# A change to a kernel

A Trainium2 kernel in Tile. Each change is traced through the code before it is run; then its result is given, and at the end why.

## The inputs

The reference program's inputs, by name, type and shape:

~~~text
x: float32 [16, 128, 256]
ctx_512: float32 [16, 128, 128]
itok_BxS2xS_0_7: int32 [16, 128, 128]
L0_attn_W_Q: float32 [16, 256, 64]
L0_attn_b_Q: float32 [16, 64]
L0_attn_W_K: float32 [16, 256, 64]
L0_attn_b_K: float32 [16, 64]
L0_attn_W_V: float32 [16, 256, 64]
L0_attn_b_V: float32 [16, 64]
L0_attn_W_O: float32 [16, 64, 256]
L0_attn_b_O: float32 [256]
L0_xattn_proj_in: float32 [8, 512, 256]
L0_xattn_proj_out: float32 [8, 256, 512]
L0_ffn_router_w: float32 [256, 16]
L0_ffn_wg_r: float32 [16, 256, 64]
L0_ffn_wu_r: float32 [16, 256, 64]
L0_ffn_wd_r: float32 [16, 64, 256]
L0_ffn_wg_s: float32 [2, 256, 128]
L0_ffn_wu_s: float32 [2, 256, 128]
L0_ffn_wd_s: float32 [2, 128, 256]
L1_attn_Wqkv: float32 [256, 768]
L1_attn_Wproj: float32 [256, 256]
L1_attn_bproj: float32 [256]
L1_xattn_Wq: float32 [256, 256]
L1_xattn_bq: float32 [256]
L1_xattn_Wk: float32 [128, 256]
L1_xattn_bk: float32 [256]
L1_xattn_Wv: float32 [128, 256]
L1_xattn_bv: float32 [256]
L1_xattn_Wo: float32 [256, 256]
L1_xattn_bo: float32 [256]
L1_ffn_gate_w: float32 [8, 256]
L1_ffn_gate_b: float32 [8]
L1_ffn_rms_w: float32 [8]
L1_ffn_w1: float32 [8, 256, 512]
L1_ffn_b1: float32 [8, 512]
L1_ffn_w2: float32 [8, 512, 256]
L1_ffn_b2: float32 [8, 256]
~~~

## The kernel

This version passes the check below.

~~~python
from contextlib import ExitStack
import concourse.bass as bass
import concourse.tile as tile
from concourse import mybir
from concourse.masks import make_identity
from concourse._compat import with_exitstack
F32 = mybir.dt.float32
I32 = mybir.dt.int32
AF = mybir.ActivationFunctionType
ALU = mybir.AluOpType
AX = mybir.AxisListType
P = 128
D = 256
KC = D // P
NB = 16
GB = 4
NG = NB // GB
T = GB * P
NH = 16
LAG = 2
EPS = 1e-5
EPS_RMS = 2.0 ** -23
@with_exitstack
def kernel_body(ctx: ExitStack, tc: tile.TileContext, a: dict, out: bass.AP):
    nc = tc.nc
    cp = ctx.enter_context(tc.tile_pool(name="const", bufs=1))
    wp = ctx.enter_context(tc.tile_pool(name="weights", bufs=9))
    xp = ctx.enter_context(tc.tile_pool(name="acts", bufs=5))
    p2 = ctx.enter_context(tc.tile_pool(name="p2", bufs=2))
    p3 = ctx.enter_context(tc.tile_pool(name="p3", bufs=3))
    p4 = ctx.enter_context(tc.tile_pool(name="p4", bufs=4))
    sp = ctx.enter_context(tc.tile_pool(name="small", bufs=4))
    ps = ctx.enter_context(tc.tile_pool(name="psum", bufs=2, space=bass.MemoryType.PSUM))
    def bank(tag):
        return ps.tile([P, T], F32, tag=tag, name=f"ps{tag}")
    def weight(name):
        return wp.tile([P, 2048], F32, tag="w8", name=name)
    def load_x(g):
        x = xp.tile([P, GB, D], F32, tag="x", name="x")
        nc.sync.dma_start(
            out=x, in_=a["x"][g * GB:(g + 1) * GB].rearrange("b p d -> p b d")
        )
        return x
    def load_w(name, *parts):
        w = weight(name)
        views, at = [], 0
        for part in parts:
            p_, r, c = part.shape
            v = w[:, at:at + r * c].rearrange("p (r c) -> p r c", r=r)
            nc.sync.dma_start(out=v, in_=part)
            views.append(v)
            at += r * c
        return views if len(views) > 1 else views[0]
    xs = [load_x(0)]
    wq0 = load_w("wq0", a["L0_attn_W_Q"])
    wk0 = load_w("wk0", a["L0_attn_W_K"])
    wv0 = load_w("wv0", a["L0_attn_W_V"])
    xs += [load_x(g) for g in range(1, NG)]
    wo0 = load_w("wo0", a["L0_attn_W_O"])
    def load_expert0(e):
        return load_w(f"we0_{e}", a["L0_xattn_proj_in"][e], a["L0_xattn_proj_out"][e])
    def load_expert1(e):
        return load_w(f"we1_{e}", a["L1_ffn_w1"][e], a["L1_ffn_w2"][e])
    ident = cp.tile([P, P], F32, tag="ident", name="ident")
    make_identity(nc, ident)
    ones = cp.tile([P, P], F32, tag="ones", name="ones")
    nc.gpsimd.memset(ones, 1.0)
    mhalf = cp.tile([P, GB], F32, tag="mhalf", name="mhalf")
    nc.gpsimd.memset(mhalf, -0.5)
    def keep_where(t, pattern, base, mult, fill):
        nc.gpsimd.affine_select(
            out=t, in_=t, pattern=pattern, compare_op=ALU.is_ge,
            fill=fill, base=base, channel_multiplier=mult,
        )
    def masks(name, fill, width):
        got = []
        for kind, kept, other in (("m", 1.0, 0.0), ("a", 0.0, fill)):
            t = cp.tile([P, P], F32, tag=name + kind, name=name + kind)
            nc.gpsimd.memset(t, kept)
            if width is None:
                keep_where(t, [[-1, P]], 0, 1, other)
            else:
                keep_where(t, [[-1, P]], width, 1, other)
                keep_where(t, [[1, P]], width, -1, other)
            got.append(t)
        return got
    causal = masks("causal", -100000.0, None)
    band = masks("band", -1000000000.0, 8)
    half = cp.tile([P, 2], F32, tag="half", name="half")
    nc.gpsimd.memset(half, 1.0)
    keep_where(half, [[-64, 2]], 0, 1, 0.0)
    keep_where(half, [[64, 2]], 63, -1, 0.0)
    hm = cp.tile([P, 8], F32, tag="hm", name="hm")
    nc.gpsimd.memset(hm, 1.0)
    keep_where(hm, [[-16, 8]], 0, 1, 0.0)
    keep_where(hm, [[16, 8]], 15, -1, 0.0)
    order = cp.tile([P, GB, 16], F32, tag="order", name="order")
    nc.gpsimd.iota(
        order, pattern=[[0, GB], [1, 16]], base=-16, channel_multiplier=0,
        allow_small_or_imprecise_dtypes=True,
    )
    def const(name, shape, src):
        t = cp.tile(shape, F32, tag=name, name=name)
        nc.gpsimd.dma_start(out=t, in_=src)
        return t
    def row(name):
        n = a[name].shape[1]
        return const("r_" + name, [1, n], a[name])
    def spread(name):
        n = a[name].shape[1]
        return const("b_" + name, [P, n], a[name].to_broadcast([P, n]))
    bq0 = const("bq0", [P, 8], a["L0_attn_b_Q"])
    bk0 = const("bk0", [P, 8], a["L0_attn_b_K"])
    bk0h = cp.tile([P, 2, 8], F32, tag="bk0h", name="bk0h")
    for h in range(2):
        nc.vector.tensor_scalar(bk0h[:, h, :], bk0, half[:, h:h + 1], None, ALU.mult)
    bv0 = spread("L0_attn_b_V")
    bo0 = row("L0_attn_b_O")
    ctxs = cp.tile([P, NB, P], F32, tag="ctx", name="ctx")
    nc.gpsimd.dma_start(out=ctxs, in_=a["ctx_512"].rearrange("b k s -> k b s"))
    rw = const("rw", [P, KC, 16], a["L0_ffn_router_w"])
    bp1 = row("L1_attn_bproj")
    bq1 = const("bq1", [P, KC], a["L1_xattn_bq"])
    bk1 = const("bk1", [P, KC], a["L1_xattn_bk"])
    bv1 = spread("L1_xattn_bv")
    bo1 = row("L1_xattn_bo")
    gw = const("gw", [P, KC, 8], a["L1_ffn_gate_w"])
    gb = row("L1_ffn_gate_b")
    rms = spread("L1_ffn_rms_w")
    b1 = const("b1", [P, 32], a["L1_ffn_b1"])
    b2 = const("b2", [8, D], a["L1_ffn_b2"])
    def transposed(x):
        xT = xp.tile([P, KC, T], F32, tag="xT", name="xT")
        for c in range(KC):
            pt = bank("D")
            for b in range(GB):
                nc.tensor.transpose(
                    pt[:, b * P:(b + 1) * P], x[:, b, c * P:(c + 1) * P], ident
                )
            if c == 0:
                nc.vector.tensor_copy(xT[:, c, :], pt)
            else:
                nc.scalar.copy(xT[:, c, :], pt)
        return xT
    class Norm:
        def __init__(self):
            self.r = xp.tile([P, GB, D], F32, tag="x", name="xn")
            self.mv = sp.tile([P, GB, 2], F32, tag="mv", name="mv")
        def add(self, b, x, y, scale=None):
            r = self.r[:, b, :]
            if scale is None:
                nc.vector.tensor_tensor(r, y, x[:, b, :], ALU.add)
            else:
                nc.vector.scalar_tensor_tensor(
                    out=r, in0=y, scalar=scale, in1=x[:, b, :],
                    op0=ALU.mult, op1=ALU.add,
                )
            st = sp.tile([P, 6], F32, tag="st", name="st")
            nc.vector.bn_stats(st, r)
            nc.vector.bn_aggr(self.mv[:, b, :], st)
        def done(self):
            ve = sp.tile([P, GB], F32, tag="ve", name="ve")
            nc.vector.tensor_scalar(ve, self.mv[:, :, 1], EPS, None, ALU.add)
            rstd = sp.tile([P, GB], F32, tag="rstd", name="rstd")
            nc.gpsimd.tensor_tensor(rstd, ve, mhalf, ALU.pow)
            for b in range(GB):
                nc.vector.tensor_scalar(
                    self.r[:, b, :], self.r[:, b, :],
                    self.mv[:, b, 0:1], rstd[:, b:b + 1], ALU.subtract, ALU.mult,
                )
            return self.r
    def project(pt, w, cols, xT):
        for c in range(KC):
            nc.tensor.matmul(
                pt, lhsT=w[:, c, cols], rhs=xT[:, c, :], start=c == 0, stop=c == KC - 1
            )
    def softmax(s, mask):
        if mask is not None:
            sm = p3.tile([P, 4, P], F32, tag="s", name="sm")
            wide = [m.unsqueeze(1).to_broadcast([P, 4, P]) for m in mask]
            nc.vector.tensor_tensor(sm, s, wide[0], ALU.mult)
            nc.gpsimd.tensor_tensor(sm, sm, wide[1], ALU.add)
            s = sm
        nmax = sp.tile([P, 4], F32, tag="nmax", name="nmax")
        nc.vector.tensor_reduce(nmax, s, AX.X, ALU.max, negate=True)
        e = p3.tile([P, 4, P], F32, tag="p", name="e")
        total = sp.tile([P, 4], F32, tag="total", name="total")
        for h in range(4):
            nc.scalar.activation(
                e[:, h, :], s[:, h, :], AF.Exp, bias=nmax[:, h:h + 1],
                accum_out=total[:, h:h + 1],
            )
        inv = sp.tile([P, 4], F32, tag="inv", name="inv")
        nc.vector.reciprocal(inv, total)
        return e, inv
    def attend(z, e, inv, v):
        width = z.shape[2]
        pt = bank("B").rearrange("p (h q) -> p h q", h=4)
        for h in range(4):
            nc.tensor.transpose(pt[:, h, :], e[:, h, :], ident)
        eT = p3.tile([P, 4, P], F32, tag="pt", name="eT")
        nc.scalar.copy(eT, pt)
        n = 4 * width
        pz = bank("D")[:, :n]
        for h in range(4):
            cols = slice(h * width, (h + 1) * width)
            nc.tensor.matmul(pz[:, cols], lhsT=eT[:, h, :], rhs=v[:, cols], start=True, stop=True)
        nc.vector.tensor_tensor(
            z, pz.rearrange("p (h e) -> p h e", h=4),
            inv.unsqueeze(2).to_broadcast([P, 4, width]), ALU.mult,
        )
    def turned(zT, z):
        pt = bank("D")[:, :D].rearrange("p (c q) -> p c q", c=2)
        for c in range(2):
            nc.tensor.transpose(pt[:, c, :], z[:, c * P:(c + 1) * P], ident)
        nc.scalar.copy(zT, pt)
    def pipelined(first, second, units):
        ahead = []
        for u in units:
            ahead.append((u, first(u)))
            if len(ahead) > LAG:
                u0, got = ahead.pop(0)
                second(u0, got)
        for u0, got in ahead:
            second(u0, got)
    def attention0(x, xT):
        norm = Norm()
        qkv = {}
        zT = [None] * 4
        def project_quad(j):
            qT = p2.tile([P, 2, T], F32, tag="qT", name="qT")
            kT = p2.tile([P, 2, 2, T], F32, tag="kT", name="kT")
            v = p2.tile([P, GB, D], F32, tag="v", name="v")
            for i in range(2):
                c = 2 * j + i
                cols = slice(c * P, (c + 1) * P)
                pq = bank("C")
                project(pq, wq0, cols, xT)
                nc.vector.tensor_scalar(
                    qT[:, i, :], pq, bq0[:, c:c + 1], 0.125, ALU.add, ALU.mult
                )
                pk = bank("C")
                project(pk, wk0, cols, xT)
                for h in range(2):
                    nc.scalar.activation(
                        kT[:, i, h, :], pk, AF.Identity,
                        bias=bk0h[:, h, c:c + 1], scale=half[:, h:h + 1],
                    )
            cols = slice(j * D, (j + 1) * D)
            for b in range(0, GB, 2):
                pv = bank("C").rearrange("p (b f) -> p b f", b=2)
                for i in range(2):
                    for c in range(KC):
                        nc.tensor.matmul(
                            pv[:, i, :], lhsT=xT[:, c, (b + i) * P:(b + i + 1) * P],
                            rhs=wv0[:, c, cols], start=c == 0, stop=c == KC - 1,
                        )
                nc.vector.tensor_tensor(
                    v[:, b:b + 2, :], pv,
                    bv0[:, cols].unsqueeze(1).to_broadcast([P, 2, D]), ALU.add,
                )
            qkv[j] = qT, kT, v
        def scores(u):
            j, b = u
            if b == 0:
                project_quad(j)
            qT, kT, _ = qkv[j]
            s = bank("A").rearrange("p (h k) -> p h k", h=4)
            at = slice(b * P, (b + 1) * P)
            for i in range(2):
                nc.tensor.matmul(
                    s[:, 2 * i:2 * i + 2, :], lhsT=qT[:, i, at], rhs=kT[:, i, :, at],
                    start=True, stop=True,
                )
            return softmax(s, causal)
        def values(u, got):
            j, b = u
            z = p2.tile([P, D], F32, tag="z", name="z")
            attend(z.rearrange("p (h e) -> p h e", h=4), *got, qkv[j][2][:, b, :])
            if b == 0:
                zT[j] = p4.tile([P, 2, T], F32, tag="big", name="zT")
            turned(zT[j][:, :, b * P:(b + 1) * P], z)
            if j == 3:
                po = bank("C")[:, :D]
                nc.tensor.matmul(po, lhsT=ones[0:1, :], rhs=bo0, start=True, stop=False)
                for c in range(8):
                    nc.tensor.matmul(
                        po, lhsT=zT[c // 2][:, c % 2, b * P:(b + 1) * P], rhs=wo0[:, c, :],
                        start=False, stop=c == 7,
                    )
                norm.add(b, x, po)
        pipelined(scores, values, [(j, b) for j in range(4) for b in range(GB)])
        return norm.done()
    def attention16(x, qT, kT, v, wo, bo, mask):
        norm = Norm()
        zs = {}
        blocks = {}
        def scores(u):
            b, j = u
            at = slice(b * P, (b + 1) * P)
            if j % 2 == 0:
                kb = p4.tile([P, 8, P], F32, tag="big", name="kb")
                nc.gpsimd.tensor_tensor(
                    kb, kT[:, j // 2, at].unsqueeze(1).to_broadcast([P, 8, P]),
                    hm.unsqueeze(2).to_broadcast([P, 8, P]), ALU.mult,
                )
                blocks[b, j // 2] = kb
            kb = blocks[b, j // 2]
            s = bank("A")
            nc.tensor.matmul(
                s, lhsT=qT[:, j // 2, at],
                rhs=kb[:, (j % 2) * 4:(j % 2) * 4 + 4, :].rearrange("p h k -> p (h k)"),
                start=True, stop=True,
            )
            return softmax(s.rearrange("p (h k) -> p h k", h=4), mask)
        def values(u, got):
            b, j = u
            if j == 0:
                zs[b] = p2.tile([P, D], F32, tag="z", name="z")
            cols = slice(j * 64, (j + 1) * 64)
            attend(zs[b][:, cols].rearrange("p (h e) -> p h e", h=4), *got, v[:, b, cols])
            if j == 3:
                zT = p3.tile([P, 2, P], F32, tag="pt", name="zT16")
                turned(zT, zs[b])
                po = bank("C")[:, :D]
                nc.tensor.matmul(po, lhsT=ones[0:1, :], rhs=bo, start=True, stop=False)
                for c in range(KC):
                    nc.tensor.matmul(
                        po, lhsT=zT[:, c, :], rhs=wo[:, c, :], start=False, stop=c == KC - 1
                    )
                norm.add(b, x, po)
        pipelined(scores, values, [(b, j) for b in range(GB) for j in range(4)])
        return norm.done()
    def queries16(xT, w, bias):
        qT = p2.tile([P, KC, T], F32, tag="qT", name="qT")
        for c in range(KC):
            pq = bank("C")
            project(pq, w, slice(c * P, (c + 1) * P), xT)
            if bias is None:
                nc.vector.tensor_scalar(qT[:, c, :], pq, 0.25, None, ALU.mult)
            else:
                nc.vector.tensor_scalar(
                    qT[:, c, :], pq, bias[:, c:c + 1], 0.25, ALU.add, ALU.mult
                )
        return qT
    def attention1(x, xT):
        wqkv, wo = w_attn1
        qT = queries16(xT, wqkv, None)
        kT = p2.tile([P, KC, T], F32, tag="kT", name="kT")
        for c in range(KC):
            pk = bank("C")
            project(pk, wqkv, slice(D + c * P, D + (c + 1) * P), xT)
            nc.scalar.copy(kT[:, c, :], pk)
        v = p2.tile([P, GB, D], F32, tag="v", name="v")
        for b in range(0, GB, 2):
            pv = bank("C").rearrange("p (b f) -> p b f", b=2)
            for i in range(2):
                for c in range(KC):
                    nc.tensor.matmul(
                        pv[:, i, :], lhsT=xT[:, c, (b + i) * P:(b + i + 1) * P],
                        rhs=wqkv[:, c, 2 * D:3 * D], start=c == 0, stop=c == KC - 1,
                    )
            nc.scalar.copy(v[:, b:b + 2, :], pv)
        return attention16(x, qT, kT, v, wo, bp1, band)
    def cross1(x, xT, g):
        wq, wk, wv, wo = w_cross1
        qT = queries16(xT, wq, bq1)
        pc = bank("D")
        for b in range(GB):
            nc.tensor.transpose(pc[:, b * P:(b + 1) * P], ctxs[:, g * GB + b, :], ident)
        cT = p3.tile([P, T], F32, tag="s", name="cT")
        nc.vector.tensor_copy(cT, pc)
        kT = p2.tile([P, KC, T], F32, tag="kT", name="kT")
        for c in range(KC):
            pk = bank("C")
            nc.tensor.matmul(
                pk, lhsT=wk[:, 0, c * P:(c + 1) * P], rhs=cT, start=True, stop=True
            )
            nc.scalar.activation(kT[:, c, :], pk, AF.Identity, bias=bk1[:, c:c + 1])
        v = p2.tile([P, GB, D], F32, tag="v", name="v")
        for b in range(0, GB, 2):
            pv = bank("C").rearrange("p (b f) -> p b f", b=2)
            for i in range(2):
                nc.tensor.matmul(
                    pv[:, i, :], lhsT=cT[:, (b + i) * P:(b + i + 1) * P], rhs=wv[:, 0, :],
                    start=True, stop=True,
                )
            nc.vector.tensor_tensor(
                v[:, b:b + 2, :], pv, bv1.unsqueeze(1).to_broadcast([P, 2, D]), ALU.add
            )
        return attention16(x, qT, kT, v, wo, bo1, None)
    def accumulate(hidden, down, n, start=None):
        acc = [bank(t)[:, :D] for t in "AABB"]
        if start is not None:
            for b in range(GB):
                start(acc[b])
        held = hidden(0)
        for i in range(n):
            ahead = hidden(i + 1) if i + 1 < n else None
            for b in range(GB):
                nc.tensor.matmul(
                    acc[b], lhsT=held[:, b * P:(b + 1) * P], rhs=down(i),
                    start=i == 0 and start is None, stop=i == n - 1,
                )
            held = ahead
        return acc
    def ensemble0(x, xT, g):
        it = p2.tile([P, GB, P], I32, tag="v", name="it")
        nc.sync.dma_start(
            out=it, in_=a["itok_BxS2xS_0_7"][g * GB:(g + 1) * GB].rearrange("b k s -> k b s")
        )
        cx = ctxs[:, g * GB:(g + 1) * GB, :].rearrange("p b s -> p (b s)")
        gates = {}
        def gate(e):
            chose = p3.tile([P, T], F32, tag="s", name="chose")
            nc.vector.scalar_tensor_tensor(
                out=chose, in0=it.rearrange("p b s -> p (b s)"), scalar=float(e), in1=cx,
                op0=ALU.is_equal, op1=ALU.mult,
            )
            pg = bank("D")
            nc.tensor.matmul(pg, lhsT=ones, rhs=chose, start=True, stop=True)
            gt = p3.tile([P, T], F32, tag="p", name="gt")
            nc.scalar.copy(gt, pg)
            return gt
        def hidden(i):
            e, c = divmod(i, 4)
            if i == 0:
                gates[0] = gate(0)
            if c == 1 and e < 7:
                gates[e + 1] = gate(e + 1)
            ph = bank("C")
            project(ph, w_exp0[e][0], slice(c * P, (c + 1) * P), xT)
            hT = p3.tile([P, T], F32, tag="pt", name="hT")
            nc.vector.scalar_tensor_tensor(
                out=hT, in0=ph, scalar=0.0, in1=gates[e], op0=ALU.max, op1=ALU.mult
            )
            return hT
        acc = accumulate(hidden, lambda i: w_exp0[i // 4][1][:, i % 4, :], 32)
        norm = Norm()
        for b in range(GB):
            norm.add(b, x, acc[b])
        return norm.done()
    def small(tag, n=16):
        return p2.tile([P, GB, n], F32, tag=tag, name=tag)
    def narrow(tag):
        return p2.tile([P, GB], F32, tag=tag, name=tag)
    def wide(t, n):
        return t.unsqueeze(2).to_broadcast([P, GB, n])
    def spreader():
        sel = p4.tile([16, 1024], F32, tag="big", name="sel")
        nc.gpsimd.memset(sel, 1.0)
        keep_where(sel, [[1, 1024]], 0, -64, 0.0)
        keep_where(sel, [[-1, 1024]], 63, 64, 0.0)
        return sel
    def route(xT):
        pl = bank("D")[:, :GB * 16].rearrange("p (b e) -> p b e", b=GB)
        for b in range(GB):
            for c in range(KC):
                nc.tensor.matmul(
                    pl[:, b, :], lhsT=xT[:, c, b * P:(b + 1) * P], rhs=rw[:, c, :],
                    start=c == 0, stop=c == KC - 1,
                )
        nm = narrow("r_nm")
        nc.vector.tensor_reduce(nm, pl, AX.X, ALU.max, negate=True)
        pr = small("r_p")
        nc.vector.tensor_tensor(pr, pl, wide(nm, 16), ALU.add)
        nc.scalar.activation(pr, pr, AF.Exp)
        tot = narrow("r_t")
        nc.vector.tensor_reduce(tot, pr, AX.X, ALU.add)
        nc.vector.reciprocal(tot, tot)
        nc.vector.tensor_tensor(pr, pr, wide(tot, 16), ALU.mult)
        def best(p, k):
            m = narrow(f"r_m{k}")
            nc.vector.tensor_reduce(m, p, AX.X, ALU.max)
            at = small(f"r_at{k}")
            nc.vector.tensor_tensor(at, p, wide(m, 16), ALU.is_equal)
            nc.vector.tensor_tensor(at, at, order, ALU.mult)
            first = narrow(f"r_f{k}")
            nc.vector.tensor_reduce(first, at, AX.X, ALU.min)
            one = small(f"r_o{k}")
            nc.vector.tensor_tensor(one, at, wide(first, 16), ALU.is_equal)
            return m, one
        m1, o1 = best(pr, 1)
        rest = small("r_rest")
        nc.vector.scalar_tensor_tensor(
            out=rest, in0=o1, scalar=-2.0, in1=pr, op0=ALU.mult, op1=ALU.add
        )
        m2, o2 = best(rest, 2)
        den = narrow("r_den")
        nc.vector.tensor_tensor(den, m1, m2, ALU.add)
        nc.vector.tensor_scalar(den, den, 1e-9, None, ALU.add)
        nc.vector.reciprocal(den, den)
        for m, o in ((m1, o1), (m2, o2)):
            nc.vector.tensor_tensor(m, m, den, ALU.mult)
            nc.vector.tensor_tensor(o, o, wide(m, 16), ALU.mult)
        nc.vector.tensor_tensor(o1, o1, o2, ALU.add)
        pt = bank("D")[0:16, :]
        for b in range(GB):
            nc.tensor.transpose(pt[:, b * P:(b + 1) * P], o1[:, b, :], ident)
        comb = p2.tile([16, T], F32, tag="qT", name="comb")
        nc.vector.tensor_copy(comb, pt)
        return comb
    def experts0(x, xT):
        wgr, wur, wdr = w_ffn0
        wgs, wus, wds = w_shared0
        comb = route(xT)
        def hidden(i):
            shared = i < 2
            j = i if shared else i - 2
            cols = slice(j * P, (j + 1) * P)
            pg = bank("C")
            project(pg, wgs if shared else wgr, cols, xT)
            pu = bank("D")
            project(pu, wus if shared else wur, cols, xT)
            sg = p3.tile([P, T], F32, tag="s", name="sg")
            nc.scalar.activation(sg, pg, AF.Silu)
            hT = p3.tile([P, T], F32, tag="pt", name="hT")
            if shared:
                nc.vector.tensor_tensor(hT, sg, pu, ALU.mult)
            else:
                pc = bank("C")
                nc.tensor.matmul(pc, lhsT=sel[:, cols], rhs=comb, start=True, stop=True)
                gu = p3.tile([P, T], F32, tag="p", name="gu")
                nc.vector.tensor_tensor(gu, sg, pu, ALU.mult)
                nc.vector.tensor_tensor(hT, gu, pc, ALU.mult)
            return hT
        acc = accumulate(hidden, lambda i: wds[:, i, :] if i < 2 else wdr[:, i - 2, :], 10)
        norm = Norm()
        for b in range(GB):
            norm.add(b, x, acc[b])
        return norm.done()
    def gate1(xT):
        pl = bank("D")[:, :GB * 8].rearrange("p (b e) -> p b e", b=GB)
        for b in range(GB):
            nc.tensor.matmul(pl[:, b, :], lhsT=ones[0:1, :], rhs=gb, start=True, stop=False)
            for c in range(KC):
                nc.tensor.matmul(
                    pl[:, b, :], lhsT=xT[:, c, b * P:(b + 1) * P], rhs=gw[:, c, :],
                    start=False, stop=c == KC - 1,
                )
        lo = small("g_l", 8)
        nc.vector.tensor_copy(lo, pl)
        sq = small("g_s", 8)
        nc.vector.tensor_tensor(sq, lo, lo, ALU.mult)
        ms = narrow("g_ms")
        nc.vector.tensor_reduce(ms, sq, AX.X, ALU.add)
        nc.vector.tensor_scalar(ms, ms, 0.125, EPS_RMS, ALU.mult, ALU.add)
        rs = narrow("g_rs")
        nc.gpsimd.tensor_tensor(rs, ms, mhalf, ALU.pow)
        nc.vector.tensor_tensor(lo, lo, wide(rs, 8), ALU.mult)
        nc.vector.tensor_tensor(
            lo, lo, rms.unsqueeze(1).to_broadcast([P, GB, 8]), ALU.mult
        )
        nm = narrow("g_nm")
        nc.vector.tensor_reduce(nm, lo, AX.X, ALU.max, negate=True)
        nc.vector.tensor_tensor(lo, lo, wide(nm, 8), ALU.add)
        nc.scalar.activation(lo, lo, AF.Exp, scale=2.0)
        g = narrow("g_g")
        nc.vector.tensor_reduce(g, lo, AX.X, ALU.add)
        nc.vector.reciprocal(g, g)
        den = narrow("g_d")
        nc.vector.tensor_scalar(den, g, 1e-6, None, ALU.add)
        nc.vector.reciprocal(den, den)
        nc.vector.tensor_tensor(g, g, den, ALU.mult)
        return g
    def experts1(x, xT):
        ng = gate1(xT)
        def hidden(i):
            e, c = divmod(i, 4)
            ph = bank("C")
            project(ph, w_exp1[e][0], slice(c * P, (c + 1) * P), xT)
            hT = p3.tile([P, T], F32, tag="pt", name="hT")
            nc.scalar.activation(hT, ph, AF.Gelu, bias=b1[:, i:i + 1])
            return hT
        def biases(acc):
            nc.tensor.matmul(acc, lhsT=ones[0:8, :], rhs=b2, start=True, stop=False)
        acc = accumulate(hidden, lambda i: w_exp1[i // 4][1][:, i % 4, :], 32, biases)
        norm = Norm()
        for b in range(GB):
            norm.add(b, x, acc[b], ng[:, b:b + 1])
        return norm.done()
    def layer(f, xs, xTs, last=False):
        ys, yTs = [], []
        for g in range(NG):
            y = f(xs[g], xTs[g], g)
            ys.append(y)
            if last:
                nc.sync.dma_start(
                    out=out[g * GB:(g + 1) * GB].rearrange("b p d -> p b d"), in_=y
                )
            else:
                yTs.append(transposed(y))
        return ys, yTs
    w_exp0 = [load_expert0(e) for e in range(5)]
    xTs = [transposed(x) for x in xs]
    xs, xTs = layer(lambda x, xT, g: attention0(x, xT), xs, xTs)
    w_exp0 += [load_expert0(e) for e in range(5, 8)]
    w_ffn0 = [load_w("wgr", a["L0_ffn_wg_r"])]
    xs, xTs = layer(ensemble0, xs, xTs)
    w_ffn0 += [load_w("wur", a["L0_ffn_wu_r"]), load_w("wdr", a["L0_ffn_wd_r"])]
    w_shared0 = load_w("ws", a["L0_ffn_wg_s"], a["L0_ffn_wu_s"], a["L0_ffn_wd_s"])
    w_attn1 = load_w("wa1", a["L1_attn_Wqkv"], a["L1_attn_Wproj"])
    w_cross1 = load_w(
        "wx1", a["L1_xattn_Wq"], a["L1_xattn_Wk"], a["L1_xattn_Wv"], a["L1_xattn_Wo"]
    )
    w_exp1 = [load_expert1(e) for e in range(3)]
    sel = spreader()
    xs, xTs = layer(lambda x, xT, g: experts0(x, xT), xs, xTs)
    w_exp1 += [load_expert1(e) for e in range(3, 7)]
    xs, xTs = layer(lambda x, xT, g: attention1(x, xT), xs, xTs)
    w_exp1.append(load_expert1(7))
    xs, xTs = layer(cross1, xs, xTs)
    layer(lambda x, xT, g: experts1(x, xT), xs, xTs, last=True)
def _layouts(inputs):
    import numpy as np
    v = {k: np.asarray(t) for k, t in inputs.items()}
    def chunks(w):
        *lead, k, n = w.shape
        w = w.reshape(*lead, k // P, P, n)
        return np.swapaxes(w, -3, -2)
    def heads(w):
        return np.transpose(w, (1, 0, 2)).reshape(w.shape[1], -1)
    o = {k: v[k] for k in ("x", "ctx_512", "itok_BxS2xS_0_7")}
    for k in ("W_Q", "W_K", "W_V"):
        o[f"L0_attn_{k}"] = chunks(heads(v[f"L0_attn_{k}"]))
    o["L0_attn_W_O"] = chunks(v["L0_attn_W_O"].reshape(-1, D))
    for k in ("b_Q", "b_K"):
        o[f"L0_attn_{k}"] = v[f"L0_attn_{k}"].reshape(8, P).T
    o["L0_attn_b_V"] = v["L0_attn_b_V"].reshape(1, -1)
    o["L0_attn_b_O"] = v["L0_attn_b_O"].reshape(1, -1)
    for k in ("proj_in", "proj_out"):
        o[f"L0_xattn_{k}"] = chunks(np.swapaxes(v[f"L0_xattn_{k}"], 1, 2))
    o["L0_ffn_router_w"] = chunks(v["L0_ffn_router_w"])
    for k in ("wg_r", "wu_r", "wg_s", "wu_s"):
        o[f"L0_ffn_{k}"] = chunks(heads(v[f"L0_ffn_{k}"]))
    for k in ("wd_r", "wd_s"):
        o[f"L0_ffn_{k}"] = chunks(v[f"L0_ffn_{k}"].reshape(-1, D))
    o["L1_attn_Wqkv"] = chunks(v["L1_attn_Wqkv"])
    o["L1_attn_Wproj"] = chunks(v["L1_attn_Wproj"])
    o["L1_attn_bproj"] = v["L1_attn_bproj"].reshape(1, -1)
    for k in ("Wq", "Wk", "Wv"):
        o[f"L1_xattn_{k}"] = chunks(v[f"L1_xattn_{k}"])
    o["L1_xattn_Wo"] = chunks(v["L1_xattn_Wo"])
    for k in ("bq", "bk"):
        o[f"L1_xattn_{k}"] = v[f"L1_xattn_{k}"].reshape(KC, P).T
    for k in ("bv", "bo"):
        o[f"L1_xattn_{k}"] = v[f"L1_xattn_{k}"].reshape(1, -1)
    o["L1_ffn_gate_w"] = chunks(v["L1_ffn_gate_w"].T)
    for k in ("gate_b", "rms_w"):
        o[f"L1_ffn_{k}"] = v[f"L1_ffn_{k}"].reshape(1, -1)
    for k in ("w1", "w2"):
        o[f"L1_ffn_{k}"] = chunks(v[f"L1_ffn_{k}"])
    o["L1_ffn_b1"] = v["L1_ffn_b1"].reshape(32, P).T
    o["L1_ffn_b2"] = v["L1_ffn_b2"]
    return {k: np.ascontiguousarray(t) for k, t in o.items()}
def kernel(**inputs):
    import concourse.bacc as _bacc
    from concourse.bass_utils import run_bass_kernel_spmd as _run
    nc = _bacc.Bacc("TRN2", target_bir_lowering=False, num_devices=1)
    arrays, args = {}, {}
    for name, t in _layouts(inputs).items():
        arrays[f"in_{name}"] = t
        args[name] = nc.dram_tensor(
            f"in_{name}", t.shape, mybir.dt.from_np(t.dtype), kind="ExternalInput"
        ).ap()
    out = nc.dram_tensor("out_0", (NB, P, D), F32, kind="ExternalOutput").ap()
    with tile.TileContext(nc) as tc:
        kernel_body(tc, args, out)
    r = _run(nc, [arrays], core_ids=[0])
    return r.results[0]["out_0"]
~~~

## The check

Each version is built for the chip and then run in the instruction-level simulator with its race detector on. The run must end, and the outputs must be finite and agree with the reference within bounds. A version can fail by a data race, a semaphore race, a deadlock, NaN or inf, wrong values, a read of memory that it has not written, or a refusal by the build. The simulator fills memory that was never written with NaN and refuses most reads of bytes that still belong to an earlier tile. Tile gives a tile its slot at its first write; tiles of one tag take their slots in the order in which the code first writes them, while other ready work may be reordered; a deadlock over slots is found when the kernel is built. The race detector takes semaphore waits and drains, with what follows from them, as order. Queue order serves between TensorE's matmuls and transposes, except in the row-tile case below; on another engine it does not order a compute instruction's write after an earlier compute instruction's read, whatever the distance. It also counts as data races, when nothing orders them, two engines on one PSUM bank and 32-partition quadrant, reads included; two matmuls from different row tiles of one tiling mode into one bank and quadrant; and two Pool instructions in which different Q7 cores both read or both write the same 16 partitions, the cores being counted from each operand's start partition. A wait on an engine's compute instruction covers its earlier compute instructions. Most reads of SBUF or PSUM bytes last written under another tensor's name are refused, padding included.

## Change 1, to the kernel above

~~~diff
--- before.py
+++ after.py
@@ -24,25 +24,23 @@
 def kernel_body(ctx: ExitStack, tc: tile.TileContext, a: dict, out: bass.AP):
     nc = tc.nc
     cp = ctx.enter_context(tc.tile_pool(name="const", bufs=1))
-    wp = ctx.enter_context(tc.tile_pool(name="weights", bufs=9))
+    wp = ctx.enter_context(tc.tile_pool(name="weights", bufs=3))
     xp = ctx.enter_context(tc.tile_pool(name="acts", bufs=5))
     p2 = ctx.enter_context(tc.tile_pool(name="p2", bufs=2))
     p3 = ctx.enter_context(tc.tile_pool(name="p3", bufs=3))
-    p4 = ctx.enter_context(tc.tile_pool(name="p4", bufs=4))
+    p4 = ctx.enter_context(tc.tile_pool(name="p4", bufs=3))
     sp = ctx.enter_context(tc.tile_pool(name="small", bufs=4))
     ps = ctx.enter_context(tc.tile_pool(name="psum", bufs=2, space=bass.MemoryType.PSUM))
     def bank(tag):
         return ps.tile([P, T], F32, tag=tag, name=f"ps{tag}")
-    def weight(name):
-        return wp.tile([P, 2048], F32, tag="w8", name=name)
     def load_x(g):
         x = xp.tile([P, GB, D], F32, tag="x", name="x")
         nc.sync.dma_start(
             out=x, in_=a["x"][g * GB:(g + 1) * GB].rearrange("b p d -> p b d")
         )
         return x
-    def load_w(name, *parts):
-        w = weight(name)
+    def load_w(pool, name, *parts):
+        w = pool.tile([P, 2048], F32, tag=pool.name, name=name)
         views, at = [], 0
         for part in parts:
             p_, r, c = part.shape
@@ -51,16 +49,20 @@
             views.append(v)
             at += r * c
         return views if len(views) > 1 else views[0]
+    first = ExitStack()
+    f1 = first.enter_context(tc.tile_pool(name="first1", bufs=4))
+    f3 = first.enter_context(tc.tile_pool(name="first3", bufs=1))
+    f2 = first.enter_context(tc.tile_pool(name="first2", bufs=2))
     xs = [load_x(0)]
-    wq0 = load_w("wq0", a["L0_attn_W_Q"])
-    wk0 = load_w("wk0", a["L0_attn_W_K"])
-    wv0 = load_w("wv0", a["L0_attn_W_V"])
+    wq0 = load_w(f1, "wq0", a["L0_attn_W_Q"])
+    wk0 = load_w(f1, "wk0", a["L0_attn_W_K"])
+    wv0 = load_w(f1, "wv0", a["L0_attn_W_V"])
     xs += [load_x(g) for g in range(1, NG)]
-    wo0 = load_w("wo0", a["L0_attn_W_O"])
+    wo0 = load_w(f1, "wo0", a["L0_attn_W_O"])
     def load_expert0(e):
-        return load_w(f"we0_{e}", a["L0_xattn_proj_in"][e], a["L0_xattn_proj_out"][e])
+        return load_w(wp, f"we0_{e}", a["L0_xattn_proj_in"][e], a["L0_xattn_proj_out"][e])
     def load_expert1(e):
-        return load_w(f"we1_{e}", a["L1_ffn_w1"][e], a["L1_ffn_w2"][e])
+        return load_w(wp, f"we1_{e}", a["L1_ffn_w1"][e], a["L1_ffn_w2"][e])
     ident = cp.tile([P, P], F32, tag="ident", name="ident")
     make_identity(nc, ident)
     ones = cp.tile([P, P], F32, tag="ones", name="ones")
@@ -99,23 +101,23 @@
         order, pattern=[[0, GB], [1, 16]], base=-16, channel_multiplier=0,
         allow_small_or_imprecise_dtypes=True,
     )
-    def const(name, shape, src):
-        t = cp.tile(shape, F32, tag=name, name=name)
+    def const(name, shape, src, pool=None):
+        t = (pool or cp).tile(shape, F32, tag=name, name=name)
         nc.gpsimd.dma_start(out=t, in_=src)
         return t
-    def row(name):
+    def row(name, pool=None):
         n = a[name].shape[1]
-        return const("r_" + name, [1, n], a[name])
-    def spread(name):
+        return const("r_" + name, [1, n], a[name], pool)
+    def spread(name, pool=None):
         n = a[name].shape[1]
-        return const("b_" + name, [P, n], a[name].to_broadcast([P, n]))
+        return const("b_" + name, [P, n], a[name].to_broadcast([P, n]), pool)
     bq0 = const("bq0", [P, 8], a["L0_attn_b_Q"])
     bk0 = const("bk0", [P, 8], a["L0_attn_b_K"])
     bk0h = cp.tile([P, 2, 8], F32, tag="bk0h", name="bk0h")
     for h in range(2):
         nc.vector.tensor_scalar(bk0h[:, h, :], bk0, half[:, h:h + 1], None, ALU.mult)
-    bv0 = spread("L0_attn_b_V")
-    bo0 = row("L0_attn_b_O")
+    bv0 = spread("L0_attn_b_V", f3)
+    bo0 = row("L0_attn_b_O", f3)
     ctxs = cp.tile([P, NB, P], F32, tag="ctx", name="ctx")
     nc.gpsimd.dma_start(out=ctxs, in_=a["ctx_512"].rearrange("b k s -> k b s"))
     rw = const("rw", [P, KC, 16], a["L0_ffn_router_w"])
@@ -132,7 +134,7 @@
     def transposed(x):
         xT = xp.tile([P, KC, T], F32, tag="xT", name="xT")
         for c in range(KC):
-            pt = bank("D")
+            pt = bank("O")
             for b in range(GB):
                 nc.tensor.transpose(
                     pt[:, b * P:(b + 1) * P], x[:, b, c * P:(c + 1) * P], ident
@@ -195,13 +197,13 @@
         return e, inv
     def attend(z, e, inv, v):
         width = z.shape[2]
-        pt = bank("B").rearrange("p (h q) -> p h q", h=4)
+        pt = bank("O").rearrange("p (h q) -> p h q", h=4)
         for h in range(4):
             nc.tensor.transpose(pt[:, h, :], e[:, h, :], ident)
         eT = p3.tile([P, 4, P], F32, tag="pt", name="eT")
         nc.scalar.copy(eT, pt)
         n = 4 * width
-        pz = bank("D")[:, :n]
+        pz = bank("O")[:, :n]
         for h in range(4):
             cols = slice(h * width, (h + 1) * width)
             nc.tensor.matmul(pz[:, cols], lhsT=eT[:, h, :], rhs=v[:, cols], start=True, stop=True)
@@ -210,7 +212,7 @@
             inv.unsqueeze(2).to_broadcast([P, 4, width]), ALU.mult,
         )
     def turned(zT, z):
-        pt = bank("D")[:, :D].rearrange("p (c q) -> p c q", c=2)
+        pt = bank("O")[:, :D].rearrange("p (c q) -> p c q", c=2)
         for c in range(2):
             nc.tensor.transpose(pt[:, c, :], z[:, c * P:(c + 1) * P], ident)
         nc.scalar.copy(zT, pt)
@@ -229,17 +231,17 @@
         zT = [None] * 4
         def project_quad(j):
             qT = p2.tile([P, 2, T], F32, tag="qT", name="qT")
-            kT = p2.tile([P, 2, 2, T], F32, tag="kT", name="kT")
+            kT = f2.tile([P, 2, 2, T], F32, tag="kT", name="kT")
             v = p2.tile([P, GB, D], F32, tag="v", name="v")
             for i in range(2):
                 c = 2 * j + i
                 cols = slice(c * P, (c + 1) * P)
-                pq = bank("C")
+                pq = bank("O")
                 project(pq, wq0, cols, xT)
                 nc.vector.tensor_scalar(
                     qT[:, i, :], pq, bq0[:, c:c + 1], 0.125, ALU.add, ALU.mult
                 )
-                pk = bank("C")
+                pk = bank("O")
                 project(pk, wk0, cols, xT)
                 for h in range(2):
                     nc.scalar.activation(
@@ -248,7 +250,7 @@
                     )
             cols = slice(j * D, (j + 1) * D)
             for b in range(0, GB, 2):
-                pv = bank("C").rearrange("p (b f) -> p b f", b=2)
+                pv = bank("O").rearrange("p (b f) -> p b f", b=2)
                 for i in range(2):
                     for c in range(KC):
                         nc.tensor.matmul(
@@ -265,7 +267,7 @@
             if b == 0:
                 project_quad(j)
             qT, kT, _ = qkv[j]
-            s = bank("A").rearrange("p (h k) -> p h k", h=4)
+            s = bank("S").rearrange("p (h k) -> p h k", h=4)
             at = slice(b * P, (b + 1) * P)
             for i in range(2):
                 nc.tensor.matmul(
@@ -281,7 +283,7 @@
                 zT[j] = p4.tile([P, 2, T], F32, tag="big", name="zT")
             turned(zT[j][:, :, b * P:(b + 1) * P], z)
             if j == 3:
-                po = bank("C")[:, :D]
+                po = bank("O")[:, :D]
                 nc.tensor.matmul(po, lhsT=ones[0:1, :], rhs=bo0, start=True, stop=False)
                 for c in range(8):
                     nc.tensor.matmul(
@@ -306,7 +308,7 @@
                 )
                 blocks[b, j // 2] = kb
             kb = blocks[b, j // 2]
-            s = bank("A")
+            s = bank("S")
             nc.tensor.matmul(
                 s, lhsT=qT[:, j // 2, at],
                 rhs=kb[:, (j % 2) * 4:(j % 2) * 4 + 4, :].rearrange("p h k -> p (h k)"),
@@ -322,7 +324,7 @@
             if j == 3:
                 zT = p3.tile([P, 2, P], F32, tag="pt", name="zT16")
                 turned(zT, zs[b])
-                po = bank("C")[:, :D]
+                po = bank("O")[:, :D]
                 nc.tensor.matmul(po, lhsT=ones[0:1, :], rhs=bo, start=True, stop=False)
                 for c in range(KC):
                     nc.tensor.matmul(
@@ -334,7 +336,7 @@
     def queries16(xT, w, bias):
         qT = p2.tile([P, KC, T], F32, tag="qT", name="qT")
         for c in range(KC):
-            pq = bank("C")
+            pq = bank("O")
             project(pq, w, slice(c * P, (c + 1) * P), xT)
             if bias is None:
                 nc.vector.tensor_scalar(qT[:, c, :], pq, 0.25, None, ALU.mult)
@@ -346,14 +348,14 @@
     def attention1(x, xT):
         wqkv, wo = w_attn1
         qT = queries16(xT, wqkv, None)
-        kT = p2.tile([P, KC, T], F32, tag="kT", name="kT")
+        kT = later["p2"].tile([P, KC, T], F32, tag="kT16", name="kT")
         for c in range(KC):
-            pk = bank("C")
+            pk = bank("O")
             project(pk, wqkv, slice(D + c * P, D + (c + 1) * P), xT)
             nc.scalar.copy(kT[:, c, :], pk)
         v = p2.tile([P, GB, D], F32, tag="v", name="v")
         for b in range(0, GB, 2):
-            pv = bank("C").rearrange("p (b f) -> p b f", b=2)
+            pv = bank("O").rearrange("p (b f) -> p b f", b=2)
             for i in range(2):
                 for c in range(KC):
                     nc.tensor.matmul(
@@ -365,21 +367,21 @@
     def cross1(x, xT, g):
         wq, wk, wv, wo = w_cross1
         qT = queries16(xT, wq, bq1)
-        pc = bank("D")
+        pc = bank("O")
         for b in range(GB):
             nc.tensor.transpose(pc[:, b * P:(b + 1) * P], ctxs[:, g * GB + b, :], ident)
         cT = p3.tile([P, T], F32, tag="s", name="cT")
         nc.vector.tensor_copy(cT, pc)
-        kT = p2.tile([P, KC, T], F32, tag="kT", name="kT")
+        kT = later["p2"].tile([P, KC, T], F32, tag="kT16", name="kT")
         for c in range(KC):
-            pk = bank("C")
+            pk = bank("O")
             nc.tensor.matmul(
                 pk, lhsT=wk[:, 0, c * P:(c + 1) * P], rhs=cT, start=True, stop=True
             )
             nc.scalar.activation(kT[:, c, :], pk, AF.Identity, bias=bk1[:, c:c + 1])
         v = p2.tile([P, GB, D], F32, tag="v", name="v")
         for b in range(0, GB, 2):
-            pv = bank("C").rearrange("p (b f) -> p b f", b=2)
+            pv = bank("O").rearrange("p (b f) -> p b f", b=2)
             for i in range(2):
                 nc.tensor.matmul(
                     pv[:, i, :], lhsT=cT[:, (b + i) * P:(b + i + 1) * P], rhs=wv[:, 0, :],
@@ -390,47 +392,54 @@
             )
         return attention16(x, qT, kT, v, wo, bo1, None)
     def accumulate(hidden, down, n, start=None):
-        acc = [bank(t)[:, :D] for t in "AABB"]
+        sums = [bank("M").rearrange("p (b d) -> p b d", b=2) for _ in range(2)]
+        acc = [sums[b // 2][:, b % 2, :] for b in range(GB)]
         if start is not None:
-            for b in range(GB):
-                start(acc[b])
+            for t in sums:
+                start(t)
         held = hidden(0)
         for i in range(n):
             ahead = hidden(i + 1) if i + 1 < n else None
             for b in range(GB):
-                nc.tensor.matmul(
+                got = nc.tensor.matmul(
                     acc[b], lhsT=held[:, b * P:(b + 1) * P], rhs=down(i),
-                    start=i == 0 and start is None, stop=i == n - 1,
-                )
+                    start=i == 0 and start is None and b % 2 == 0, stop=i == n - 1,
+                    skip_group_check=True,
+                )
+                if i == 0 and start is None:
+                    tc.keep_in_program_order(got)
             held = ahead
         return acc
     def ensemble0(x, xT, g):
-        it = p2.tile([P, GB, P], I32, tag="v", name="it")
+        it = f2.tile([P, GB, P], I32, tag="it", name="it")
         nc.sync.dma_start(
             out=it, in_=a["itok_BxS2xS_0_7"][g * GB:(g + 1) * GB].rearrange("b k s -> k b s")
         )
         cx = ctxs[:, g * GB:(g + 1) * GB, :].rearrange("p b s -> p (b s)")
         gates = {}
+        w_exp0 = {}
         def gate(e):
-            chose = p3.tile([P, T], F32, tag="s", name="chose")
+            chose = f2.tile([P, T], F32, tag="chose", name="chose")
             nc.vector.scalar_tensor_tensor(
                 out=chose, in0=it.rearrange("p b s -> p (b s)"), scalar=float(e), in1=cx,
                 op0=ALU.is_equal, op1=ALU.mult,
             )
-            pg = bank("D")
+            pg = bank("H")
             nc.tensor.matmul(pg, lhsT=ones, rhs=chose, start=True, stop=True)
-            gt = p3.tile([P, T], F32, tag="p", name="gt")
+            gt = f2.tile([P, T], F32, tag="gt", name="gt")
             nc.scalar.copy(gt, pg)
             return gt
         def hidden(i):
             e, c = divmod(i, 4)
+            if c == 0:
+                w_exp0[e] = load_expert0(e)
             if i == 0:
                 gates[0] = gate(0)
             if c == 1 and e < 7:
                 gates[e + 1] = gate(e + 1)
-            ph = bank("C")
+            ph = bank("H")
             project(ph, w_exp0[e][0], slice(c * P, (c + 1) * P), xT)
-            hT = p3.tile([P, T], F32, tag="pt", name="hT")
+            hT = p3.tile([P, T], F32, tag="hT", name="hT")
             nc.vector.scalar_tensor_tensor(
                 out=hT, in0=ph, scalar=0.0, in1=gates[e], op0=ALU.max, op1=ALU.mult
             )
@@ -447,13 +456,13 @@
     def wide(t, n):
         return t.unsqueeze(2).to_broadcast([P, GB, n])
     def spreader():
-        sel = p4.tile([16, 1024], F32, tag="big", name="sel")
+        sel = later["p1"].tile([16, 1024], F32, tag="sel", name="sel")
         nc.gpsimd.memset(sel, 1.0)
         keep_where(sel, [[1, 1024]], 0, -64, 0.0)
         keep_where(sel, [[-1, 1024]], 63, 64, 0.0)
         return sel
     def route(xT):
-        pl = bank("D")[:, :GB * 16].rearrange("p (b e) -> p b e", b=GB)
+        pl = bank("O")[:, :GB * 16].rearrange("p (b e) -> p b e", b=GB)
         for b in range(GB):
             for c in range(KC):
                 nc.tensor.matmul(
@@ -494,10 +503,10 @@
             nc.vector.tensor_tensor(m, m, den, ALU.mult)
             nc.vector.tensor_tensor(o, o, wide(m, 16), ALU.mult)
         nc.vector.tensor_tensor(o1, o1, o2, ALU.add)
-        pt = bank("D")[0:16, :]
+        pt = bank("O")[0:16, :]
         for b in range(GB):
             nc.tensor.transpose(pt[:, b * P:(b + 1) * P], o1[:, b, :], ident)
-        comb = p2.tile([16, T], F32, tag="qT", name="comb")
+        comb = later["p1"].tile([16, T], F32, tag="comb", name="comb")
         nc.vector.tensor_copy(comb, pt)
         return comb
     def experts0(x, xT):
@@ -508,19 +517,19 @@
             shared = i < 2
             j = i if shared else i - 2
             cols = slice(j * P, (j + 1) * P)
-            pg = bank("C")
+            pg = bank("H")
             project(pg, wgs if shared else wgr, cols, xT)
-            pu = bank("D")
+            pu = bank("H")
             project(pu, wus if shared else wur, cols, xT)
-            sg = p3.tile([P, T], F32, tag="s", name="sg")
+            sg = later["p2"].tile([P, T], F32, tag="sg", name="sg")
             nc.scalar.activation(sg, pg, AF.Silu)
-            hT = p3.tile([P, T], F32, tag="pt", name="hT")
+            hT = p3.tile([P, T], F32, tag="hT", name="hT")
             if shared:
                 nc.vector.tensor_tensor(hT, sg, pu, ALU.mult)
             else:
-                pc = bank("C")
+                pc = bank("H")
                 nc.tensor.matmul(pc, lhsT=sel[:, cols], rhs=comb, start=True, stop=True)
-                gu = p3.tile([P, T], F32, tag="p", name="gu")
+                gu = later["p1"].tile([P, T], F32, tag="gu", name="gu")
                 nc.vector.tensor_tensor(gu, sg, pu, ALU.mult)
                 nc.vector.tensor_tensor(hT, gu, pc, ALU.mult)
             return hT
@@ -530,7 +539,7 @@
             norm.add(b, x, acc[b])
         return norm.done()
     def gate1(xT):
-        pl = bank("D")[:, :GB * 8].rearrange("p (b e) -> p b e", b=GB)
+        pl = bank("O")[:, :GB * 8].rearrange("p (b e) -> p b e", b=GB)
         for b in range(GB):
             nc.tensor.matmul(pl[:, b, :], lhsT=ones[0:1, :], rhs=gb, start=True, stop=False)
             for c in range(KC):
@@ -565,52 +574,68 @@
         return g
     def experts1(x, xT):
         ng = gate1(xT)
+        w_exp1 = {}
         def hidden(i):
             e, c = divmod(i, 4)
-            ph = bank("C")
+            if c == 0:
+                w_exp1[e] = load_expert1(e)
+            ph = bank("H")
             project(ph, w_exp1[e][0], slice(c * P, (c + 1) * P), xT)
-            hT = p3.tile([P, T], F32, tag="pt", name="hT")
+            hT = p3.tile([P, T], F32, tag="hT", name="hT")
             nc.scalar.activation(hT, ph, AF.Gelu, bias=b1[:, i:i + 1])
             return hT
         def biases(acc):
-            nc.tensor.matmul(acc, lhsT=ones[0:8, :], rhs=b2, start=True, stop=False)
+            nc.tensor.matmul(
+                acc, lhsT=ones[0:8, :], rhs=b2.unsqueeze(1).to_broadcast([8, 2, D]),
+                start=True, stop=False, skip_group_check=True,
+            )
         acc = accumulate(hidden, lambda i: w_exp1[i // 4][1][:, i % 4, :], 32, biases)
         norm = Norm()
         for b in range(GB):
             norm.add(b, x, acc[b], ng[:, b:b + 1])
         return norm.done()
-    def layer(f, xs, xTs, last=False):
-        ys, yTs = [], []
-        for g in range(NG):
-            y = f(xs[g], xTs[g], g)
-            ys.append(y)
-            if last:
-                nc.sync.dma_start(
-                    out=out[g * GB:(g + 1) * GB].rearrange("b p d -> p b d"), in_=y
-                )
-            else:
-                yTs.append(transposed(y))
-        return ys, yTs
-    w_exp0 = [load_expert0(e) for e in range(5)]
     xTs = [transposed(x) for x in xs]
-    xs, xTs = layer(lambda x, xT, g: attention0(x, xT), xs, xTs)
-    w_exp0 += [load_expert0(e) for e in range(5, 8)]
-    w_ffn0 = [load_w("wgr", a["L0_ffn_wg_r"])]
-    xs, xTs = layer(ensemble0, xs, xTs)
-    w_ffn0 += [load_w("wur", a["L0_ffn_wu_r"]), load_w("wdr", a["L0_ffn_wd_r"])]
-    w_shared0 = load_w("ws", a["L0_ffn_wg_s"], a["L0_ffn_wu_s"], a["L0_ffn_wd_s"])
-    w_attn1 = load_w("wa1", a["L1_attn_Wqkv"], a["L1_attn_Wproj"])
+    later = {}
+    def run(layer, g, last=False):
+        y = layer(xs[g], xTs[g], g)
+        if last:
+            nc.sync.dma_start(
+                out=out[g * GB:(g + 1) * GB].rearrange("b p d -> p b d"), in_=y
+            )
+        else:
+            xs[g], xTs[g] = y, transposed(y)
+    def a0(x, xT, g):
+        return attention0(x, xT)
+    def f0(x, xT, g):
+        return experts0(x, xT)
+    def a1(x, xT, g):
+        return attention1(x, xT)
+    def e1(x, xT, g):
+        return experts1(x, xT)
+    for g in range(NG):
+        run(a0, g)
+    for g in range(NG):
+        run(ensemble0, g)
+    first.close()
+    f4 = ctx.enter_context(tc.tile_pool(name="later4", bufs=4, reuse_waits="tile"))
+    later["p1"] = ctx.enter_context(tc.tile_pool(name="later1", bufs=1, reuse_waits="tile"))
+    later["p2"] = ctx.enter_context(tc.tile_pool(name="later2", bufs=2, reuse_waits="tile"))
+    w_ffn0 = [
+        load_w(f4, n, a[f"L0_ffn_{n}"]) for n in ("wg_r", "wu_r", "wd_r")
+    ]
+    w_shared0 = load_w(f4, "ws", a["L0_ffn_wg_s"], a["L0_ffn_wu_s"], a["L0_ffn_wd_s"])
+    f5 = ctx.enter_context(tc.tile_pool(name="later5", bufs=2, reuse_waits="tile"))
+    w_attn1 = load_w(f5, "wa1", a["L1_attn_Wqkv"], a["L1_attn_Wproj"])
     w_cross1 = load_w(
-        "wx1", a["L1_xattn_Wq"], a["L1_xattn_Wk"], a["L1_xattn_Wv"], a["L1_xattn_Wo"]
+        f5, "wx1", a["L1_xattn_Wq"], a["L1_xattn_Wk"], a["L1_xattn_Wv"], a["L1_xattn_Wo"]
     )
-    w_exp1 = [load_expert1(e) for e in range(3)]
     sel = spreader()
-    xs, xTs = layer(lambda x, xT, g: experts0(x, xT), xs, xTs)
-    w_exp1 += [load_expert1(e) for e in range(3, 7)]
-    xs, xTs = layer(lambda x, xT, g: attention1(x, xT), xs, xTs)
-    w_exp1.append(load_expert1(7))
-    xs, xTs = layer(cross1, xs, xTs)
-    layer(lambda x, xT, g: experts1(x, xT), xs, xTs, last=True)
+    order_of = [
+        (f0, 0), (f0, 1), (a1, 0), (f0, 2), (a1, 1), (f0, 3), (cross1, 0), (a1, 2),
+        (cross1, 1), (e1, 0), (a1, 3), (cross1, 2), (e1, 1), (cross1, 3), (e1, 2), (e1, 3),
+    ]
+    for layer, g in order_of:
+        run(layer, g, layer is e1)
 def _layouts(inputs):
     import numpy as np
     v = {k: np.asarray(t) for k, t in inputs.items()}
~~~

### Trace

1. The diff, in order.
 - Pools: `weights` goes 9→3 bufs and `p4` goes 4→3. `weight()` is removed, and `load_w` takes a pool and uses `pool.name` as tag.
 - `first` stack: `first1` (4), `first3` (1) and `first2` (2) hold the layer-0 attention weights, `bv0`/`bo0`, and kT/it/chose/gt.
 - `const`, `row` and `spread` take a pool.
 - PSUM tags A, B, C, D become O, S, H, M.
 - attention0: kT moves to `f2`, scores to S, everything else to O. `zT[j]` stays in `p4` under "big".
 - attention1/cross1: kT moves to `later["p2"]` as kT16.
 - `accumulate`: four one-bank sums become two banks of two halves, with a changed `start` and a program-order pin.
 - ensemble0/experts1: weights are loaded inside `hidden`, and hT has its own tag.
 - experts0: sel, comb, sg and gu move to `later`.
 - `biases` writes a whole bank through a broadcast b2.
 - The driver becomes `run` with an interleaved `order_of`; `first.close()` precedes the later pools.

2. PSUM. Four tags with `bufs=2`, each tile [128, 512] fp32 = one 2 KiB bank, give 8 banks. That is exactly the 8 per partition that the Trainium skill's page on PSUM gives.

3. SBUF in bytes per partition, padding small tiles to 32.
 - const without bv0/bo0: ident, ones and four masks 3072; mhalf, half, hm 96; order 256; bq0, bk0, bk0h 128; ctx 8192; rw 128; bp1, bv1, bo1 3072; bq1, bk1 64; gw, gb, rms 128; b1 128; b2 1024. Sum 16288.
 - weights 3·8192 = 24576; acts 2·5·4096 = 40960.
 - p2: qT 4096, v 4096, z 1024, routing and gating smalls 2176, so 11392·2 = 22784.
 - p3: s, p, pt, hT at 2048 each ·3 = 24576. p4 3·4096 = 12288. small 7·32·4 = 896.
 - Base: 142368.
 - First stack: 32768 + (4096+1024) + 2·(8192+3·2048 = 14336) = 66560, total 208928.
 - Later pools: 32768 + 8192 + 2·6144 + 16384 = 69632, total 212000.
 - The usable size is about 208 KiB (about 212,800), so both phases fit, the later one by only about 800. A fourth "big" slot of 4096 would not fit there, which explains the p4 cut.

4. Does every user of "big" manage with 3 slots? First user: attention16. `kb` is written at j = 0 and j = 2, and read only by the score matmuls of that pair. Trips: (b0,j0) slot 0, (b0,j2) slot 1, (b1,j0) slot 2; (b1,j2) waits for the S matmuls of (b0,j0) and (b0,j1). Those do not depend on the new kb, so this use turns over.

5. Second user: attention0. `zT = [None] * 4`, and `if b == 0: zT[j] = p4.tile([P, 2, T], F32, tag="big", name="zT")`. Units run j = 0..3, each with b = 0..3. Values of (0,0) first write zT[0], slot 0; (1,0) zT[1], slot 1; (2,0) zT[2], slot 2. All readers of zT are in the `if j == 3` block: `lhsT=zT[c // 2][:, c % 2, b * P:(b + 1) * P]`, c = 0..7. So when (3,0) arrives, zT[0], zT[1] and zT[2] have had no reader at all. zT[3] needs a slot at its first write, the `nc.scalar.copy(zT, pt)` in `turned`.

6. When can slot 0 be released? After every accessor of zT[0], the last being the po matmul c = 1 of unit (3,3). zT[1] and zT[2] likewise are read up to (3,3), by c = 3 and c = 5. So question: could the scheduler hoist those po matmuls ahead of the zT[3] copy, since c = 0..5 do not read zT[3]?

7. Follow bank O, 2 slots, first-written in code order. Unit (3,0): pz, then the `turned` bank pt, whose only reader is the copy into zT[3], which is blocked. pt keeps one O slot. Then po of b = 0 takes the other once pz is drained; its c = 0..5 can run, but c = 6 reads `zT[3][:, 0, 0:128]`, which is unwritten. So po(0) is neither finished nor read by `norm.add`, and keeps the second O slot. The next O tile (attend's pt of unit (3,1)) cannot be given a bank, and po(3), which holds the last reads of zT[0], comes later still in that tag. Hence the zT[3] copy waits for po(3), and po(3) waits for an O slot that the copy must free.

8. Could the cycle open with the two O banks there are? po(3)'s c = 0, 1, with those of po(0) to po(2), would free zT[0], but step 7 shows they cannot get a bank. The cycle is closed on every schedule. It arises already in `run(a0, 0)`; with 4 slots each zT had its own.

9. `accumulate`: start with b = 0 clears the whole bank's bits on the four quadrants; b = 1 with start false finds clear bits and overwrites its columns 256..511. `tc.keep_in_program_order(got)` pins the first four, so b = 0 goes before b = 1. With `biases`, one matmul with N = 2·256 = 512 writes the whole bank, and later ones add. The sum is right.

10. Streamed weights: wp has 3 slots, and expert e is loaded at i = 4e. At i = 4, expert 0 still serves `down(3)`; expert 3 takes slot 0 at i = 12, whose readers ended at `down(3)`. No cycle. The gate tiles: gt of e+1 is written at c = 1 of e, needing gates[e-1], last read by hidden(4e-1). This closes with 2 slots.

11. Interleaved driver: x and xT each have four live plus one new in 5 slots. Groups go f0, a1, cross1, e1 in order for each g, for example (f0,0), (a1,0), (cross1,0), (e1,0). `sel` is written by `spreader()` before the first f0. What `reuse_waits="tile"` does inside the builder is not printed; nothing here leans on it.

12. Weighing: space fits narrowly, and the PSUM groups and streamed weights hold. The one certain fault is the fourth zT in a three-slot tag, met in the first attention group. The forecast is that the build finds a slot deadlock. A space refusal is the lesser alternative, given the narrow margin of about 800 bytes.

Verdict before the run: it deadlocks (chance of passing: 3 in 100).

### Result

The version deadlocked.

~~~text
DeadlockException: Deadlock detected!
Tile we0_3_3407 (needed by I-3408, InstDMACopy from kernel.py::48) is waiting for a slot of tag 'weights' of pool 'weights' (bufs=3); all of that tag's slots are held by we0_0_3270, we0_1_3317, we0_2_3362.
Tile it_4072 (needed by I-4073, InstDMACopy from kernel.py::415) is waiting for a slot of tag 'it' (without tag= or offset=, a tile's tag is its name) of pool 'first2' (bufs=2); all of that tag's slots are held by it_3266, it_3669.
Tile chose_3374 (needed by I-3375, InstTensorScalarPtr from kernel.py::423) is waiting for a slot of tag 'chose' (without tag= or offset=, a tile's tag is its name) of pool 'first2' (bufs=2); all of that tag's slots are held by chose_3284, chose_3329.
Tile zT_837 (needed by I-841, InstTensorCopy from kernel.py::218) is waiting for a slot of tag 'big' of pool 'p4' (bufs=3); all of that tag's slots are held by zT_327, zT_497, zT_667.
Tile psO_873 (needed by I-874, InstMatmult from kernel.py::202) is waiting for a slot of tag 'O' of pool 'psum' (bufs=2); all of that tag's slots are held by psO_838, psO_842.
If the tiles on a line above must be live at the same time, raise bufs= for their tag or give some of them another tag.
  line 692, in kernel: with tile.TileContext(nc) as tc:
~~~

## Trying a fix

Steps 5 to 7 found it: zT_837 is zT[3], and zT_327, zT_497 and zT_667 are zT[0] to zT[2], filling pool 'p4', tag 'big'; psO_873 is the starved bank. The fourth value needs storage outside 'big', yet only one block at a time.

~~~diff
--- before.py
+++ after.py
@@ -280,7 +280,12 @@
             z = p2.tile([P, D], F32, tag="z", name="z")
             attend(z.rearrange("p (h e) -> p h e", h=4), *got, qkv[j][2][:, b, :])
-            if b == 0:
-                zT[j] = p4.tile([P, 2, T], F32, tag="big", name="zT")
-            turned(zT[j][:, :, b * P:(b + 1) * P], z)
+            here = slice(b * P, (b + 1) * P)
+            if j == 3:
+                zT[3] = p3.tile([P, 2, P], F32, tag="pt", name="zT3")
+                turned(zT[3], z)
+            else:
+                if b == 0:
+                    zT[j] = p4.tile([P, 2, T], F32, tag="big", name="zT")
+                turned(zT[j][:, :, here], z)
             if j == 3:
                 po = bank("O")[:, :D]
@@ -288,5 +293,6 @@
                 for c in range(8):
                     nc.tensor.matmul(
-                        po, lhsT=zT[c // 2][:, c % 2, b * P:(b + 1) * P], rhs=wo0[:, c, :],
+                        po, lhsT=zT[c // 2][:, c % 2, here if c < 6 else slice(0, P)],
+                        rhs=wo0[:, c, :],
                         start=False, stop=c == 7,
                     )
~~~

Only three zT tiles now use 'big'. Each zT3 is 1024 bytes in a 2048-byte 'pt' slot and is last read by its own po, before the next eT in the code, so three slots turn over. No pool grows, so the totals of step 3 stand. The remaining risks are the narrow margin of about 800 bytes of the later pools and a race in the reused space or shared banks that the deadlock hid; a pass is likelier. Chance of passing: 83 in 100.

The patched version passed the check.

The patched version passed, so the slot deadlock is gone for the check, and it is shown in the simulator only, not on a chip. The patch cures the fault: zT[3] no longer asks for a fourth "big" slot, and no pool grows. Each zT3 now shares the three "pt" slots with eT. The printed code shows no other place to mend: `kb` turns over in three slots. The two hunks were tested together.

## Why change 1 failed

A tag has only `bufs=` slots, and a slot frees only after the last use of its tile. When the last use of every tile that holds one of these slots itself needs the waiting tile, directly or through another full tag, no order of the instructions helps. The rule comes from how Tile gives out slots. Before the change, `bufs=4` on `p4` gave each zT of a group its own slot.

On a chip. The build stops while the instructions are being ordered, so no program exists and nothing reaches a chip.

The trace in hindsight. Steps 5 to 7 decided it, and they hold. The message's `weights`, `it` and `chose` lines do not contradict step 10: they are later tiles waiting behind attention0. The byte counts of step 3 hold on a recount. The patched version keeps the PSUM groups, the streamed weights and the interleaved driver, so the doubts closed in steps 9 to 11 are settled for this simulator. Step 11 left `reuse_waits="tile"` open, as its builder lines are not printed, and did not lean on it.

To carry over. When a change lowers a pool's `bufs`, count for every user of the tag how many tiles are first written before the earliest one's last reader. Then check whether that reader itself depends on the tile that is waiting, directly or through another full tag such as a PSUM bank. If space is short, ask whether the extra tile has to live that long: one used block by block can take a short-lived slot elsewhere.
